# A change to a kernel

A Trainium2 kernel in Tile for eight cores. Each change is traced through the code before it is run; then its result is given, and at the end why.

## The inputs

From the reference program:

~~~python
kernel_name = 'mk_conv_attn_hybrid_d2_conv_nhwc96_b0d37e'
~~~

The reference program's inputs, by name, type and shape, before any split over the cores:

~~~text
x: bfloat16 [4, 64, 64, 96]
L0_conv_ln_gamma: bfloat16 [96]
L0_conv_ln_beta: bfloat16 [96]
L0_conv_W_in: bfloat16 [96, 4896]
L0_conv_b_in: bfloat16 [4896]
L0_conv_W_out: bfloat16 [96, 96]
L0_conv_b_out: bfloat16 [96]
L1_attn_Wqkv: bfloat16 [96, 288]
L1_attn_bqkv: bfloat16 [288]
L1_attn_Wff: bfloat16 [96, 96]
L1_attn_bff: bfloat16 [96]
L1_ffn_W1: bfloat16 [384, 96]
L1_ffn_b1: bfloat16 [384]
L1_ffn_W2: bfloat16 [96, 384]
L1_ffn_b2: bfloat16 [96]
~~~

## The kernel

This version passes the check below.

~~~python
import numpy as np
import ml_dtypes
import concourse.bass as bass
from concourse import mybir
from concourse.libnrt import get_dma_mask_from_physical, logical_to_physical_core_id
from concourse.libnrt import PhysicalAddress
BF = mybir.dt.bfloat16
F32 = mybir.dt.float32
F16 = mybir.dt.float16
U16 = mybir.dt.uint16
AL = mybir.AluOpType
AF = mybir.ActivationFunctionType
ET = mybir.EngineType
LNEXP = "natural_log_exp_and_others"
SIGMOID = "sigmoid_and_others"
NU = 24
PLAN = ((0, 2, 0, 0, 128), (2, 4, 1, 0, 128), (4, 6, 2, 0, 128), (6, 7, 3, 0, 64), (7, 8, 3, 64, 64))
ONE_BF2 = float(np.array([1, 1], ml_dtypes.bfloat16).view(np.float32)[0])
ONE_HF2 = float(np.array([1, 1], np.float16).view(np.float32)[0])
C = 96
H = 48
T = 4096
CH = 512
NCH = T // CH
NG = 4
GRP = 512
MAGIC = float(3 * 2 ** 30)
def input_shard_spec():
    return {"x": (("core_a", "core_b"), None, None, None)}
def _tables():
    bf = np.zeros((128, 128 + 144 + 96 + 96 + 64 + 96 + 64 * 12), np.float32)
    off = {}
    pos = 0
    def put(name, arr):
        nonlocal pos
        off[name] = (pos, arr.shape[0], arr.shape[1])
        bf[: arr.shape[0], pos:pos + arr.shape[1]] = arr
        pos += arr.shape[1]
    put("ident", np.eye(128, dtype=np.float32))
    ind = np.zeros((128, 144), np.float32)
    for cg in range(3):
        for p in range(128):
            ind[p, cg * 48 + cg * 16 + p // 8] = 1.0
    put("ind", ind)
    j = -1.0 / 96.0
    jhi = float(np.float32(j).astype(ml_dtypes.bfloat16))
    put("jhi", np.full((96, 96), jhi, np.float32))
    put("jlo", np.full((96, 96), j - jhi, np.float32))
    oh = np.zeros((96, 64), np.float32)
    for k in range(8):
        oh[:, k * 8 + k] = 1.0
    put("oh", oh)
    hm = np.zeros((96, 96), np.float32)
    for h in range(6):
        hm[h * 16:(h + 1) * 16, h * 16:(h + 1) * 16] = 16.0
    put("hm", hm)
    sel = np.zeros((8, 8 * 96), np.float32)
    for k in range(8):
        sel[k, k * 96:(k + 1) * 96] = 1.0
    put("sel", sel)
    f = np.zeros((96, 288), np.float32)
    f[:, 0:96] = np.eye(96) - 1.0 / 96.0
    for c in range(96):
        g = c // 3
        f[g * 3:(g + 1) * 3, 96 + c] = 1.0 / 3.0
    f[:, 192:288] = np.eye(96)
    return bf.astype(ml_dtypes.bfloat16), off, f
def kernel(tc, ins, outs):
    nc = tc.nc
    out = outs[0]
    x = ins["x"]
    tab, off, ftab = _tables()
    tab_d = nc.inline_tensor(tab, name="tab_bf")
    ftab_d = nc.inline_tensor(ftab, name="tab_f32")
    one_d = (nc.inline_tensor(np.ones((1, T), ml_dtypes.bfloat16), name="one_bf"),
             nc.inline_tensor(np.ones((1, T), np.float16), name="one_hf"))
    W_in, b_in = ins["L0_conv_W_in"], ins["L0_conv_b_in"]
    with (
        tc.sbuf_pool(name="const", bufs=1) as cp,
        tc.sbuf_pool(name="work", bufs=2) as wp,
    ):
        yo = cp.tile([H, NG * GRP], BF, name="yo")
        s1o = cp.tile([C, C], BF, name="s1o")
        gath = [cp.tile([128, 8, 384], BF, name="gath%d" % g) for g in range(NG)]
        with tc.manual_schedule():
            work = body(nc, tc, ins, out, x, tab, off, tab_d, ftab_d, one_d, W_in, b_in,
                        cp, wp, yo, s1o, gath)
            next(work)
            with tc.collective(
                replica_groups=[list(range(8))],
                shared_outs=[yo[:], s1o[:], *[g[:] for g in gath]],
                sems=6 + NG,
            ) as cc:
                try:
                    work.send(cc)
                except StopIteration:
                    pass
def peer(arm, rank):
    logical = arm.logical - arm.logical % 8 + rank
    phys = logical_to_physical_core_id(logical, arm.node_id_4)
    pa = PhysicalAddress.from_phys(phys, node_id=arm.node_id_4)
    return pa, get_dma_mask_from_physical(arm.pa.phys, phys)
def body(nc, tc, ins, out, x, tab, off, tab_d, ftab_d, one_d, W_in, b_in,
         cp, wp, yo, s1o, gath):
    nc.scalar.preload_act_table_set(LNEXP)
    ones = cp.tile([128, 512], BF, name="ones")
    nc.vector.memset(ones[:].bitcast(F32), ONE_BF2)
    tabs = cp.tile([128, tab.shape[1]], BF, name="tabs")
    nc.sync.dma_start(out=tabs[:, 0:128], in_=tab_d[:, 0:128])
    xt = cp.tile([128, 8, 4, C], BF, name="xt")
    xv = x.rearrange("b h w c -> (b h w) c").rearrange("(m p j) c -> p m j c", p=128, j=4)
    for i, eng in enumerate((nc.scalar, nc.sync, nc.scalar, nc.sync)):
        eng.dma_start(out=xt[:, 2 * i:2 * i + 2], in_=xv[:, 2 * i:2 * i + 2])
    nc.scalar.dma_start(out=tabs[:, 128:], in_=tab_d[:, 128:])
    ftabs = cp.tile([C, 288], F32, name="ftabs")
    nc.gpsimd.dma_start(out=ftabs[:], in_=ftab_d[:, :])
    gamb = cp.tile([C, 1], BF, name="gamb")
    nc.gpsimd.dma_start(out=gamb[:], in_=ins["L0_conv_ln_gamma"].rearrange("(n o) -> n o", o=1))
    betab = cp.tile([C, 1], BF, name="betab")
    nc.gpsimd.dma_start(out=betab[:], in_=ins["L0_conv_ln_beta"].rearrange("(n o) -> n o", o=1))
    def K(name):
        o, r, n = off[name]
        return tabs[0:r, o:o + n]
    ident = K("ident")
    i96 = ident[0:C, 0:C]
    hb_sp = nc.sync.partition_id() % 2
    hb_pe = nc.tensor.partition_id() % 2
    NW = 3 * H + 3 * 768
    W = cp.tile([C + 1, NW], BF, name="W")
    Wn = cp.tile([128, NW], F16, name="Wn")
    nc.vector.memset(Wn[C:128, :].bitcast(F32), 0.0)
    b_in2 = b_in.rearrange("(o n) -> o n", o=1)
    big_in = W_in[:, 3 * C:].rearrange("c (k n) -> c k n", k=3)
    big_b = b_in2[:, 3 * C:].rearrange("c (k n) -> c k n", k=3)
    for base, dst in ((2 * C, 0), (0, H)):
        nc.sync.dma_start(out=W[0:C, dst:dst + H], in_=W_in[:, bass.ds(hb_sp * H + base, H)])
        nc.sync.dma_start(out=W[C:C + 1, dst:dst + H], in_=b_in2[:, bass.ds(hb_sp * H + base, H)])
    Wv = W[:, 3 * H:].rearrange("c (k n) -> c k n", k=3)
    nc.sync.dma_start(out=Wv[0:C], in_=big_in[:, :, bass.ds(hb_sp * 768, 768)])
    nc.sync.dma_start(out=Wv[C:C + 1], in_=big_b[:, :, bass.ds(hb_sp * 768, 768)])
    nc.sync.dma_start(out=W[0:C, 2 * H:3 * H], in_=W_in[:, bass.ds(hb_sp * H + C, H)])
    nc.sync.dma_start(out=W[C:C + 1, 2 * H:3 * H], in_=b_in2[:, bass.ds(hb_sp * H + C, H)])
    AO, BO, CO = 3 * H, 3 * H + 768, 3 * H + 1536
    xT = cp.tile([128, T], BF, name="xT")
    xn = cp.tile([128, T], F16, name="xn")
    nc.vector.memset(xT[C:128, :].bitcast(F32), ONE_BF2)
    ua = cp.tile([128, NG * GRP], BF, name="ua")
    w1 = cp.tile([128, 3, C], BF, name="w1")
    nc.gpsimd.dma_start(out=w1[:], in_=ins["L1_ffn_W1"].rearrange("(b p) c -> p b c", p=128))
    w2 = cp.tile([C, 384], BF, name="w2")
    nc.gpsimd.dma_start(out=w2[:], in_=ins["L1_ffn_W2"][:, :])
    b1 = cp.tile([128, 3, 1], BF, name="b1")
    nc.gpsimd.dma_start(out=b1[:], in_=ins["L1_ffn_b1"].rearrange("(b p o) -> p b o", p=128, o=1))
    b2 = cp.tile([128, C], BF, name="b2")
    nc.gpsimd.dma_start(out=b2[:], in_=ins["L1_ffn_b2"].rearrange("(o n) -> o n", o=1).to_broadcast([128, C]))
    Ib = cp.tile([128, C], BF, name="Ib")
    nc.vector.memset(Ib[C:128, :], 0.0)
    nc.gpsimd.dma_start(out=Ib[0:C, :], in_=tab_d[0:C, 0:C])
    nc.gpsimd.dma_start(out=Ib[C:C + 1, :], in_=ins["L0_conv_b_out"].rearrange("(o n) -> o n", o=1))
    Wqkv = cp.tile([128, 288], BF, name="Wqkv")
    nc.vector.memset(Wqkv[C:128, :], 0.0)
    nc.gpsimd.dma_start(out=Wqkv[0:C, :], in_=ins["L1_attn_Wqkv"][:, :])
    nc.gpsimd.dma_start(out=Wqkv[C:C + 1, :], in_=ins["L1_attn_bqkv"].rearrange("(o n) -> o n", o=1))
    Wff = cp.tile([C, C], BF, name="Wff")
    nc.gpsimd.dma_start(out=Wff[:], in_=ins["L1_attn_Wff"][:, :])
    bff = cp.tile([1, C], BF, name="bff")
    nc.gpsimd.dma_start(out=bff[:], in_=ins["L1_attn_bff"].rearrange("(o n) -> o n", o=1))
    nc.gpsimd.memset(xn[C:128, :].bitcast(F32), ONE_HF2)
    nc.gpsimd.memset(ua[C:128, :].bitcast(F32), ONE_BF2)
    for g in gath:
        nc.gpsimd.memset(g[:].rearrange("p a b -> p (a b)").bitcast(F32), 0.0)
    cc = yield
    Wo = cp.tile([H, 2, C], BF, name="Wo")
    nc.sync.dma_start(out=Wo[:, 0, :], in_=ins["L0_conv_W_out"][bass.ds(hb_sp * H, H), :])
    nc.sync.dma_start(out=Wo[:, 1, :], in_=ins["L0_conv_W_out"][bass.ds(H - hb_sp * H, H), :])
    eps = cp.tile([128, 2], F32, name="eps")
    nc.vector.memset(eps[:, 0:1], 1e-5)
    nc.vector.memset(eps[:, 1:2], 1e-3)
    du = cp.tile([C, T + 1], F16, name="du")
    nc.vector.memset(du[:, 0:1], 0.0)
    gd = cp.tile([H, T], F16, name="gd")
    ysb = [cp.tile([H, 2, 4 * p[4]], BF, name="ysb%d" % i) for i, p in enumerate(PLAN)]
    xo = cp.tile([128, NG * GRP], BF, name="xo")
    t_tok = cp.tile([128, NG, 4, C], F32, name="t_tok")
    u_tok = [cp.tile([128, PLAN[i][4] // 32, C + 1], BF, name="u_tok%d" % i) for i in range(len(PLAN))]
    for u in u_tok:
        nc.gpsimd.memset(u[:, :, C:C + 1], 1.0)
    M = cp.tile([128, C], BF, name="M")
    nc.vector.memset(M[C:128, :], 0.0)
    W1T = cp.tile([C, 3, 128], F16, name="W1T")
    W2T = cp.tile([128, 3, C], F16, name="W2T")
    b1f = cp.tile([128, 3], F32, name="b1f")
    b2h = cp.tile([128, C], F16, name="b2h")
    WqT = cp.tile([C, C + 1], BF, name="WqT")
    s1 = cp.tile([C, C], BF, name="s1")
    n1 = cp.tile([C, C], BF, name="n1")
    e97 = cp.tile([1, C + 1], BF, name="e97")
    nc.vector.memset(e97[:], 0.0)
    nc.vector.memset(e97[:, C:C + 1], 1.0)
    def q_mul(ap16):
        u = ap16.bitcast(U16)
        nc.vector.tensor_scalar(u, u, MAGIC, MAGIC, AL.add, AL.subtract)
    def moments(src, name):
        n = src.shape[1]
        bs = wp.tile([128, n, 6], F32, name=name + "b")
        mv = wp.tile([128, n, 2], F32, name=name + "m")
        for q in range(n):
            nc.vector.bn_stats(bs[:, q, :], src[:, q, :])
        for q in range(n):
            nc.vector.bn_aggr(mv[:, q, :], bs[:, q, :])
        return mv
    def rstd(mv, name):
        n = mv.shape[1]
        lv = wp.tile([128, n], F32, name=name + "l")
        nc.scalar.activation(lv[:], mv[:, :, 1], AF.Ln, bias=eps[:, 0:1])
        r = wp.tile([128, n], F32, name=name + "r")
        nc.scalar.activation(r[:], lv[:], AF.Exp, scale=-0.5)
        return r
    def center(dst, src, mv, r):
        for q in range(src.shape[1]):
            nc.vector.tensor_scalar(dst[:, q, :], src[:, q, :], mv[:, q, 0:1], r[:, q:q + 1], AL.subtract, AL.mult)
    idh = cp.tile([128, 128], F16, name="idh")
    nc.gpsimd.tensor_copy(idh[:], ident)
    Gs = cp.tile([C + 1, C + 1], F16, name="Gs")
    Hs = cp.tile([C + 1, C], BF, name="Hs")
    with (
        tc.psum_pool(name="psb", bufs=2) as psb,
        tc.psum_pool(name="psm", bufs=1) as psm,
    ):
        scan_phase(**{k: v for k, v in locals().items()})
    with tc.psum_pool(name="pst", bufs=1) as pst:
        tail_phase(**{k: v for k, v in locals().items() if k not in ("psb", "psm")})
def scan_phase(nc, tc, cc, ins, cp, wp, psb, psm, yo, s1o, xt, K, ident, i96, hb_pe, W, AO, BO, CO,
               gamb, betab, Wn, NW, Wo, Ib, Wqkv, Wff, bff, w1, w2, b1, b2, eps, ones, xT, xn, ua, du, gd, ysb, xo, t_tok, u_tok,
               M, W1T, W2T, b1f, b2h, WqT, s1, n1, e97, q_mul, moments, rstd, center, Gs, Hs, ftabs, hb_sp, **_):
    def big(shape, dt, name):
        return psb.tile(shape, dt, name=name, tag="big")
    def misc(shape, name, dt=F32):
        return psm.tile(shape, dt, name=name, tag="misc", bufs=2)
    def warm(n):
        p = misc([128, CH], "warm")
        for _ in range(n):
            nc.tensor.matmul(p[:], ones[:, 0:128], ones[:], start=True, stop=True)
    fold = cp.tile([C + 1, C + 1], F16, name="fold")
    gamf = cp.tile([C, 1], F32, name="gamf")
    nc.vector.memset(fold[C:C + 1, :], 0.0)
    nc.vector.memset(fold[C:C + 1, C:C + 1], 1.0)
    sv = cp.tile([C, 1], F32, name="sv")
    cen = cp.tile([128, C], F16, name="cen")
    nc.vector.memset(cen[C:128, :], 0.0)
    nc.vector.tensor_copy(cen[0:C, :], ftabs[:, 0:96])
    nc.vector.tensor_copy(gamf[:], gamb[:])
    nc.vector.tensor_scalar(fold[0:C, 0:C], ftabs[:, 0:96], gamf[:], None, AL.mult)
    nc.vector.tensor_copy(fold[0:C, C:C + 1], betab[:])
    warm(7)
    bst = cp.tile([C, 8, 6], F32, name="bst")
    for m in range(8):
        tp = big([C, 4, 128], BF, "tp") if m % 2 else misc([C, 4, 128], "tp", BF)
        for j in range(4):
            nc.tensor.transpose(tp[:, j, :], xt[:, m, j, :], ident)
        nc.vector.bn_stats(bst[:, m, :], tp[:].rearrange("c j p -> c (j p)"))
        nc.scalar.copy(xT[0:C, m * CH:(m + 1) * CH].rearrange("c (p j) -> c j p", j=4), tp[:])
    nc.sync.dma_start(out=xo[:].rearrange("c (k h w) -> c k h w", h=1, w=256),
                      in_=xT[:].rearrange("c (k h w) -> c k h w", h=2, w=256)[:, :, bass.ds(hb_sp, 1), :])
    folded = []
    def fold_mm(i):
        e0, e1 = i * CH, min(NW, (i + 1) * CH)
        q = misc([C + 1, CH], "wfold") if i % 3 < 2 else psm.tile([C + 1, CH], F32, name="wfy", tag="y", bufs=1)
        nc.tensor.matmul(q[:, 0:e1 - e0], fold[:], W[:, e0:e1], start=True, stop=True)
        folded.append((Wn[0:C + 1, e0:e1], q[:, 0:e1 - e0]))
    st = cp.tile([C, 8], F32, name="st")
    gs = psm.tile([C, 2], F32, name="gs", tag="kv", bufs=1)
    fold_mm(0)
    warm(4)
    nc.scalar.copy(*folded[0])
    nc.vector.bn_aggr(st[:, 0:2], bst[:].rearrange("c a b -> c (a b)"))
    nc.vector.scalar_tensor_tensor(st[:, 1:2], st[:, 0:1], st[:, 0:1], st[:, 1:2], AL.mult, AL.add)
    nc.tensor.matmul(gs[:], ftabs[:, 96:192], st[:, 0:2], start=True, stop=True)
    nc.vector.tensor_copy(st[:, 2:4], gs[:])
    nc.vector.scalar_tensor_tensor(st[:, 4:5], st[:, 2:3], st[:, 2:3], st[:, 3:4], AL.mult, AL.subtract)
    nc.scalar.activation(st[:, 5:6], st[:, 4:5], AF.Ln, bias=eps[0:C, 0:1], scale=-1.0)
    nc.scalar.activation(sv[:], st[:, 5:6], AF.Exp, scale=-0.5)
    for i in (1, 2):
        fold_mm(i)
    warm(5)
    nc.vector.tensor_copy(*folded[1])
    for i in range(4):
        sl = slice(2 * i * CH, (2 * i + 2) * CH)
        nc.vector.tensor_scalar(xn[0:C, sl], xT[0:C, sl], st[:, 2:3], sv[:], AL.subtract, AL.mult)
    sel = K("sel").rearrange("p (a b) -> p a b", a=8)
    oh = K("oh").rearrange("p (a b) -> p a b", a=8)
    vs = psm.tile([8, CH], F32, name="vs", tag="kv", bufs=1)
    sqs = []
    def square_sum(i):
        for j in range(2):
            m = 2 * i + j
            nc.tensor.matmul(vs[:], oh[:, m, :], sqs[i][:, j, :], start=(m == 0), stop=(m == 7))
    for i in range(4):
        zp = big([C, 2, CH], F32, "zp")
        for j in range(2):
            m = 2 * i + j
            nc.tensor.matmul(zp[:, j, :], cen[:], xn[:, m * CH:(m + 1) * CH], start=True, stop=True)
        sq = wp.tile([C, 2, CH], BF, name="sq")
        if i == 2:
            zs = wp.tile([C, 2, CH], F16, name="zs", bufs=1)
            nc.vector.tensor_copy(zs[:], zp[:])
            nc.vector.tensor_tensor(sq[:], zs[:], zs[:], AL.mult)
        else:
            nc.scalar.activation(sq[:], zp[:], AF.Square)
        sqs.append(sq)
        if i == 1:
            nc.vector.tensor_copy(*folded[2])
            fold_mm(3)
            warm(1)
        elif i == 2:
            fold_mm(4)
        if i:
            square_sum(i - 1)
    warm(1)
    square_sum(3)
    warm(6)
    lv = wp.tile([8, CH], F32, name="lv", bufs=1)
    nc.scalar.activation(lv[:], vs[:], AF.Ln, bias=eps[0:8, 1:2], scale=1.0 / 96.0)
    rf = wp.tile([8, CH], F16, name="rf", bufs=1)
    nc.scalar.activation(rf[:], lv[:], AF.Exp, scale=-0.5)
    nc.scalar.preload_act_table_set(SIGMOID)
    nc.vector.tensor_copy(*folded[3])
    nc.vector.tensor_copy(*folded[4])
    w1h = cp.tile([128, 3, C], F16, name="w1h")
    w1b = cp.tile([128, 3, C], BF, name="w1b")
    w2h = cp.tile([C, 384], F16, name="w2h")
    w2b = cp.tile([C, 384], BF, name="w2b")
    b1h = cp.tile([128, 3], F16, name="b1h")
    for h_, o_ in ((w1h[:], w1[:]), (w2h[:], w2[:]), (b1h[:], b1[:, :, 0]), (b2h[:], b2[:])):
        nc.vector.tensor_copy(h_, o_)
    for h_ in (w1h, w2h, b1h, b2h):
        q_mul(h_[:])
    nc.vector.tensor_copy(w1b[:], w1h[:])
    nc.vector.tensor_copy(w2b[:], w2h[:])
    nc.vector.tensor_copy(b1f[:], b1h[:])
    def weights(b):
        tp = misc([C, 128], "tw1", BF)
        nc.tensor.transpose(tp[:], w1b[:, b, :], ident)
        tp2 = misc([128, C], "tw2", BF)
        nc.tensor.transpose(tp2[:], w2b[:, b * 128:(b + 1) * 128], i96)
        yield
        nc.scalar.copy(W1T[:, b, :], tp[:])
        nc.scalar.copy(W2T[:, b, :], tp2[:])
    def wq():
        tq = misc([C, C + 1], "tq", BF)
        nc.tensor.transpose(tq[:], Wqkv[0:C + 1, 0:C], ident[0:C + 1, 0:C + 1])
        yield
        nc.scalar.copy(WqT[:], tq[:])
    def scale(m):
        sl = slice(m * CH, (m + 1) * CH)
        rb = misc([C, CH], "rb") if m % 4 not in (2, 3) else psm.tile([C, CH], F32, name="rb", tag=("y", "kv")[m % 4 - 2], bufs=1)
        nc.tensor.matmul(rb[:], sel[:, m, :], rf[:], start=True, stop=True)
        yield
        nc.vector.tensor_tensor(xn[0:C, sl], xn[0:C, sl], rb[:], AL.mult)
    def delta(m):
        sl = slice(m * CH, (m + 1) * CH)
        dup = misc([C, CH], "dup")
        nc.tensor.matmul(dup[:], Wn[:, 0:C], xn[:, sl], start=True, stop=True)
        yield
        nc.scalar.copy(du[:, m * CH + 1:(m + 1) * CH + 1], dup[:])
    def gate(m):
        sl = slice(m * CH, (m + 1) * CH)
        gp = misc([H, CH], "gp")
        nc.tensor.matmul(gp[:], Wn[:, C:C + H], xn[:, sl], start=True, stop=True)
        yield
        gsb[m] = wp.tile([H, CH], F16, name="gsb")
        nc.scalar.activation(gsb[m][:], gp[:], AF.Sigmoid)
    def gate_mul(m):
        yield
        sl = slice(m * CH, (m + 1) * CH)
        nc.vector.tensor_tensor(gd[:, sl], gsb[m][:], du[0:H, m * CH + 1:(m + 1) * CH + 1], AL.mult)
    rows, gsb = {}, {}
    def spread(m):
        yield
        c0 = m * CH
        dbc = wp.tile([128, 3, CH], F16, name="dbc")
        ubc = wp.tile([128, 3, CH], F16, name="ubc")
        for cg in range(3):
            nc.sync.dma_start(out=dbc[:, cg, :],
                              in_=du[cg * 16:(cg + 1) * 16, c0:c0 + CH].rearrange("(a o) t -> a o t", o=1).to_broadcast([16, 8, CH]))
            nc.sync.dma_start(out=ubc[:, cg, :],
                              in_=du[H + cg * 16:H + (cg + 1) * 16, c0 + 1:c0 + 1 + CH].rearrange("(a o) t -> a o t", o=1).to_broadcast([16, 8, CH]))
        rows[m] = dbc, ubc
    ind = K("ind").rearrange("p (a b) -> p a b", a=3)
    a_s, b_s, c_s, ap_, bp_, g_, cg_, yp_ = ({} for _ in range(8))
    groups = ((AO, "pa", a_s, 3), (BO, "pb", b_s, 3), (CO, "pc", c_s, 4))
    def proj(k, which):
        m, cg = divmod(k, 3)
        c0 = m * CH
        for base, name, dst, bufs in groups[which]:
            p = big([128, 2, CH], F32, name)
            for sh in range(2):
                o = base + cg * 256 + sh
                nc.tensor.matmul(p[:, sh, :], Wn[:, o:o + 255:2], xn[:, c0:c0 + CH], start=True, stop=True)
            dst[k] = wp.tile([128, 2, CH], F16, name=name + "s", bufs=bufs)
            nc.scalar.copy(dst[k][:], p[:])
    def mul_a(k):
        m, cg = divmod(k, 3)
        ap_[k] = wp.tile([128, 2, CH], F16, name="ap_")
        nc.vector.tensor_tensor(ap_[k][:], a_s.pop(k)[:], rows[m][0][:, cg:cg + 1, :].to_broadcast([128, 2, CH]), AL.mult)
    def mul_b(k, eng=nc.gpsimd):
        m, cg = divmod(k, 3)
        bp_[k] = wp.tile([128, 2, CH], F16, name="bp_", bufs=3)
        eng.tensor_tensor(bp_[k][:], b_s.pop(k)[:], rows[m][1][:, cg:cg + 1, :].to_broadcast([128, 2, CH]), AL.mult)
    def scan(k, sh):
        if sh == 0:
            g_[k] = wp.tile([128, 2, CH], BF, name="g%d" % (k % 3))
        init = 0.0 if k < 3 else g_[k - 3][:, sh, CH - 1:CH]
        nc.vector.tensor_tensor_scan(g_[k][:, sh, :], ap_[k][:, sh, :], bp_[k][:, sh, :], init, AL.mult, AL.add)
    def mul_c(k, sh=None):
        if sh is not None:
            if sh == 0:
                cg_[k] = wp.tile([128, 2, CH], BF, name="cgp", bufs=4)
            nc.vector.tensor_tensor(cg_[k][:, sh, :], c_s[k][:, sh, :], g_[k][:, sh, :], AL.mult)
            return
        cg_[k] = wp.tile([128, 2, CH], BF, name="cgp", bufs=4)
        eng = nc.vector if k % 3 == 0 or k >= NU - 2 else nc.gpsimd
        eng.tensor_tensor(cg_[k][:], c_s.pop(k)[:], g_[k][:], AL.mult)
    def total(k):
        m, cg = divmod(k, 3)
        if cg == 0:
            yp_[m] = psm.tile([H, CH], F32, name="yp", tag="y", bufs=1)
        for sh in range(2):
            nc.tensor.matmul(yp_[m][:], ind[:, cg, :], cg_[k][:, sh, :],
                             start=(cg == 0 and sh == 0), stop=(cg == 2 and sh == 1))
    def finish(m):
        c0 = m * CH
        i = next(i for i, p in enumerate(PLAN) if p[0] <= m < p[1])
        o = (m - PLAN[i][0]) * 256
        nc.vector.tensor_tensor(ysb[i][:, :, o:o + 256],
                                yp_[m][:].rearrange("c (h w) -> c h w", h=2),
                                gd[:, c0:c0 + CH].rearrange("c (h w) -> c h w", h=2), AL.mult)
    def send(i):
        yield
        k0, k1 = PLAN[i][0:2]
        for arm in tc.SwitchCoreId([ET.Pool], n=128):
            r = arm.logical % 8
            pa, mask = peer(arm, r ^ 1)
            cc.remote_dma(yo[:, k0 * 256:k1 * 256], ysb[i][:, 1 - r % 2, :], remote_sem=cc.sems[i],
                          pid=pa.pnc, routing_id=pa.rid, dma_engine_mask=mask)
    def arrive(i):
        yield
        k0, k1 = PLAN[i][0:2]
        cc.wait_inc(cc.sems[i], 16, acquire=[yo[:, k0 * 256:k1 * 256]])
    gram = [None]
    parts = {}
    def post_sum(i):
        k0, k1, grp, p0, rows = PLAN[i]
        n = rows // 32
        tp = parts[i, "tp"] = misc([128, n, C], "tps")
        for q in range(n):
            c0, c1 = k0 * 256 + q, k1 * 256
            nc.tensor.matmul(tp[:, q, :], xo[:, c0:c1:n], Ib[:], start=True, stop=False)
            nc.tensor.matmul(tp[:, q, :], ysb[i][:, bass.ds(hb_pe, 1), q::n], Wo[:, 0, :], start=False, stop=False)
            nc.tensor.matmul(tp[:, q, :], yo[:, c0:c1:n], Wo[:, 1, :], start=False, stop=True)
        yield
        parts[i, "mv"] = moments(tp, "pu%d" % n)
        if n == 4:
            nc.scalar.copy(t_tok[:, grp], tp[:])
        else:
            th = wp.tile([128, n, C], F32, name="th")
            nc.scalar.copy(th[:], tp[:])
            nc.sync.dma_start(out=t_tok[p0:p0 + rows, grp].rearrange("p (e q) c -> p e (q c)", e=2),
                              in_=th[:].rearrange("p q c -> p (q c)"))
    def post_rstd(i):
        yield
        parts[i, "r"] = rstd(parts[i, "mv"], "pu%d" % (PLAN[i][4] // 32))
    def post_norm(i):
        yield
        center(u_tok[i][:, :, 0:C], parts[i, "tp"], parts[i, "mv"], parts[i, "r"])
    def post_bias(i):
        yield
        mv, r = parts[i, "mv"], parts[i, "r"]
        parts[i, "b"] = b = wp.tile([128, 4], F32, name="nmr")
        nc.vector.scalar_tensor_tensor(b[:], mv[:, :, 0], -1.0, r[:], AL.mult, AL.mult)
    def post_scale(i):
        yield
        for q in range(4):
            nc.scalar.activation(u_tok[i][:, q, 0:C], parts[i, "tp"][:, q, :], AF.Identity,
                                 bias=parts[i, "b"][:, q:q + 1], scale=parts[i, "r"][:, q:q + 1])
    def post_gram(i):
        if gram[0] is None:
            gram[0] = psm.tile([C + 1, C + 1], F32, name="gram", tag="kv", bufs=1)
        n = PLAN[i][4] // 32
        for q in range(n):
            nc.tensor.matmul(gram[0][:], u_tok[i][:, q, :], u_tok[i][:, q, :],
                             start=(i == 0 and q == 0), stop=(i == len(PLAN) - 1 and q == n - 1))
        yield
    def post_turn(i):
        grp, p0, n = PLAN[i][2:]
        ut = misc([C, n // 32, 128], "ut", BF)
        for q in range(n // 32):
            nc.tensor.transpose(ut[:, q, :], u_tok[i][:, q, 0:C], ident)
        yield
        dst = ua[0:C, grp * GRP:(grp + 1) * GRP].rearrange("c (q p) -> c q p", q=4)
        if n == 128:
            nc.scalar.copy(dst, ut[:])
        else:
            for e in range(2):
                nc.scalar.copy(dst[:, 2 * e:2 * e + 2, p0:p0 + n], ut[:, :, e::2])
    jobs = {}
    def at(slot, fn, *args):
        jobs.setdefault(slot, []).append((fn, args))
    def table():
        yield
        nc.scalar.preload_act_table_set(LNEXP)
    for m in range(2, 8):
        at(2 * m - 3, delta, m)
        at(3 * m - 3, spread, m)
    for m, slot in enumerate((2, 4, 6, 8, 10, 11, 12, 12)):
        at(slot, gate, m)
        at(slot + 1, gate_mul, m)
    at(13, table)
    for b in range(3):
        at(20 + b // 2, weights, b)
    at(21, wq)
    late = (send, arrive, post_sum, post_rstd, post_norm, post_gram, post_turn)
    early = (send, arrive, post_sum, post_rstd, post_bias, post_scale, post_gram, post_turn)
    for i, slots in enumerate(((10, 11, 12, 13, 14, 15, 16, 17), (14, 15, 16, 17, 18, 19, 20, 21),
                               (20, 21, 22, 23, 23, 24, 25), (22, 22, 23, 24, 24, 25), (23, 24, 25, 26, 27, 28))):
        for s, fn in zip(slots, early if i < 2 else late):
            at(s, fn, i)
    def run(fn, *args):
        for _ in fn(*args):
            pass
    heads = [scale(m) for m in range(8)]
    for m in (0, 1):
        next(heads[m])
    next(heads[0], None)
    run(delta, 0)
    for m in (2, 3):
        next(heads[m])
    for m in (1, 2, 3):
        next(heads[m], None)
    run(spread, 0)
    proj(0, slice(0, 2))
    next(heads[4])
    next(heads[4], None)
    run(delta, 1)
    run(spread, 1)
    proj(0, slice(2, 3))
    proj(1, slice(0, 2))
    for m in (6, 7, 5):
        next(heads[m])
    proj(1, slice(2, 3))
    mul_a(0)
    mul_b(0, nc.vector)
    last = max(jobs)
    sums = {}
    for j in range(NU - 2):
        sums.setdefault(min(j + 3, max(j + 2, NU - 2)), []).append(j)
    NEED = {"weights": 2}
    NEED.update(dict.fromkeys(("gate_mul", "post_bias", "post_scale", "spread", "send", "arrive", "post_rstd", "post_norm", "post_gram", "table"), 0))
    for k in range(last + 1):
        if k + 2 < NU:
            proj(k + 2, slice(0, 1))
        for j in sums.get(k, ()):
            total(j)
        now = []
        for fn, args in jobs.get(k, ()):
            need = NEED.get(fn.__name__, 1)
            while now and sum(n for _, n in now) + need > 2:
                next(now.pop(0)[0], None)
            job = fn(*args)
            next(job, None)
            now.append((job, need))
        if k + 2 < NU:
            proj(k + 2, slice(1, 3))
        if k < NU:
            scan(k, 0)
        if k < 2:
            for m in ((6, 7), (5,))[k]:
                next(heads[m], None)
        if k + 1 < NU:
            mul_b(k + 1, nc.vector if k == 0 else nc.gpsimd)
            mul_a(k + 1)
        if k == NU - 1:
            mul_c(k - 1)
            total(k - 1)
            mul_c(k, 0)
        if k < NU:
            scan(k, 1)
        if 0 <= k - 1 < NU - 2:
            mul_c(k - 1)
        for j in sums.get(k, ()):
            if j % 3 == 2:
                finish(j // 3)
        if k == NU - 1:
            mul_c(k, 1)
            total(k)
            finish(7)
        for job, _ in now:
            next(job, None)
    nc.scalar.mul(Gs[:], gram[0][:], 1.0 / 64.0)
    hp = misc([C + 1, C], "hp")
    nc.tensor.matmul(hp[:], Gs[:], Wqkv[0:C + 1, C:2 * C], start=True, stop=True)
    nc.scalar.copy(Hs[:], hp[:])
    sp = misc([C, C], "sp")
    nc.tensor.matmul(sp[:], Wqkv[0:C + 1, 2 * C:3 * C], Hs[:], start=True, stop=True)
    nc.vector.tensor_tensor(s1[:], sp[:], K("hm"), AL.mult)
    for arm in tc.SwitchCoreId([ET.Pool], n=128):
        pa, mask = peer(arm, (arm.logical % 8) ^ 1)
        cc.remote_dma(s1o[:], s1[:], remote_sem=cc.sems[5], pid=pa.pnc, routing_id=pa.rid, dma_engine_mask=mask)
    for i in (3, 4):
        run(post_turn, i)
    cc.wait_inc(cc.sems[5], 16, acquire=[s1o[:]])
    n1p = misc([C, C], "n1p")
    nc.tensor.matmul(n1p[:], s1[:], Wff[:], start=True, stop=False)
    nc.tensor.matmul(n1p[:], s1o[:], Wff[:], start=False, stop=True)
    nc.vector.tensor_copy(n1[:], n1p[:])
    mp = misc([C + 1, C], "mp")
    nc.tensor.matmul(mp[:], WqT[:], n1[:], start=True, stop=False)
    nc.tensor.matmul(mp[:], e97[:], bff[:], start=False, stop=True)
    nc.vector.tensor_copy(M[0:C + 1, :], mp[:])
def tail_phase(nc, tc, cc, out, cp, wp, pst, gath, t_tok, ua, M, W1T, W2T, b1f, b2h, idh,
               q_mul, moments, rstd, center, **_):
    ov = out.rearrange("b h w c -> b (h w c)").rearrange("b (k h q e) -> b k h q e", k=8, h=2, q=64)
    def group(grp):
        hold = {}
        def attend():
            t2p = pst.tile([128, 4, C], F32, name="t2p", bufs=2)
            for q in range(4):
                o = grp * GRP + q * 128
                nc.tensor.matmul(t2p[:, q, :], ua[:, o:o + 128], M[:], start=True, stop=True)
            t2 = hold["t2"] = wp.tile([128, 4, C], F32, name="t2", bufs=4)
            nc.vector.tensor_tensor(t2[:], t2p[:], t_tok[:, grp], AL.add)
            hold["mv"] = moments(t2, "fu")
        def normal():
            r = rstd(hold["mv"], "fu")
            xk = hold["xk"] = wp.tile([128, 4, C], F16, name="xk")
            center(xk, hold["t2"], hold["mv"], r)
            q_mul(xk[:])
        def turn():
            xp = pst.tile([C, 4, 128], F16, name="xp")
            for q in range(4):
                nc.tensor.transpose(xp[:, q, :], hold["xk"][:, q, :], idh[:])
            hold["xq"] = wp.tile([C, GRP], F16, name="xq")
            nc.scalar.copy(hold["xq"][:].rearrange("c (q p) -> c q p", q=4), xp[:])
        def hidden():
            h1 = wp.tile([128, 3, GRP], F16, name="h1", tag="ubc")
            h2 = hold["h2"] = wp.tile([128, 3, GRP], F16, name="h2", tag="dbc")
            for b in range(3):
                hp = pst.tile([128, GRP], F32, name="hp", bufs=3)
                nc.tensor.matmul(hp[:], W1T[:, b, :], hold["xq"][:], start=True, stop=True)
                nc.scalar.copy(h1[:, b, :], hp[:])
                if b > 0:
                    nc.vector.tensor_scalar(h2[:, b, :], h1[:, b, :], b1f[:, b:b + 1], 0.0, AL.add, AL.max)
            nc.scalar.activation(h2[:, 0, :], h1[:, 0, :], AF.Relu, bias=b1f[:, 0:1])
            q_mul(h2[:])
        def final():
            h2 = hold["h2"]
            yq = pst.tile([128, 4, C], F32, name="yq", bufs=2)
            for q in range(4):
                for b in range(3):
                    nc.tensor.matmul(yq[:, q, :], h2[:, b, q * 128:(q + 1) * 128], W2T[:, b, :],
                                     start=(b == 0), stop=(b == 2))
            y1 = wp.tile([128, 4, C], F16, name="y1")
            nc.scalar.copy(y1[:], yq[:])
            y2 = wp.tile([128, 4, C], F16, name="y2")
            nc.vector.tensor_tensor(y2[:], y1[:], b2h[:, None, :].to_broadcast([128, 4, C]), AL.add)
            fin = gath[grp][:, 0, :]
            nc.vector.tensor_tensor(fin.rearrange("p (a b) -> p a b", a=4), hold["t2"][:], y2[:], AL.add)
        return attend, normal, turn, hidden, final
    def ship(grp):
        sem = cc.sems[6 + grp]
        for arm in tc.SwitchCoreId([ET.Pool], n=128):
            r = arm.logical % 8
            if r == 0:
                cnt = 0
                for s in range(1, 8):
                    ps = logical_to_physical_core_id(arm.logical + s, arm.node_id_4)
                    cnt += bin(get_dma_mask_from_physical(ps, arm.pa.phys)).count("1")
                cc.wait_inc(sem, cnt, acquire=[gath[grp][:]])
            else:
                pa, mask = peer(arm, 0)
                cc.remote_dma(gath[grp][:, r, :], gath[grp][:, 0, :], remote_sem=sem,
                              pid=pa.pnc, routing_id=pa.rid, dma_engine_mask=mask)
        for kk in range(2):
            for h in range(2):
                nc.sync.dma_start(out=ov[:, 2 * grp + kk, h].rearrange("b q e -> q b e"),
                                  in_=gath[grp][kk * 64:(kk + 1) * 64, h:8:2, :])
    stages = [group(grp) for grp in range(NG)]
    for step in range(NG + 4):
        for lag in (3, 4, 2, 1, 0):
            grp = step - lag
            if 0 <= grp < NG:
                stages[grp][lag]()
        if step >= 4:
            ship(step - 4)
~~~

## The check

Each version is built for the chip and then run in the instruction-level simulator with its race detector on. The run must end, and the outputs must be finite and agree with the reference within bounds. A version can fail by a data race, a semaphore race, a deadlock, NaN or inf, wrong values, a read of memory that it has not written, or a refusal by the build. The simulator fills memory that was never written with NaN and refuses most reads of bytes that still belong to an earlier tile. Tile gives a tile its slot at its first write; tiles of one tag take their slots in the order in which the code first writes them, while other ready work may be reordered; a deadlock over slots is found when the kernel is built. The race detector takes semaphore waits and drains, with what follows from them, as order. Queue order serves between TensorE's matmuls and transposes, except in the row-tile case below; on another engine it does not order a compute instruction's write after an earlier compute instruction's read, whatever the distance. It also counts as data races, when nothing orders them, two engines on one PSUM bank and 32-partition quadrant, reads included; two matmuls from different row tiles of one tiling mode into one bank and quadrant; and two Pool instructions in which different Q7 cores both read or both write the same 16 partitions, the cores being counted from each operand's start partition. A wait on an engine's compute instruction covers its earlier compute instructions. Most reads of SBUF or PSUM bytes last written under another tensor's name are refused, padding included.

## Change 1, to the kernel above

~~~diff
--- before.py
+++ after.py
@@ -300,9 +300,9 @@
         for j in range(2):
             m = 2 * i + j
             nc.tensor.matmul(zp[:, j, :], cen[:], xn[:, m * CH:(m + 1) * CH], start=True, stop=True)
-        sq = wp.tile([C, 2, CH], BF, name="sq")
+        sq = wp.tile([C, 2, CH], BF, name="sq", tag="ap_")
         if i == 2:
-            zs = wp.tile([C, 2, CH], F16, name="zs", bufs=1)
+            zs = wp.tile([C, 2, CH], F16, name="zs", tag="bp_", bufs=3)
             nc.vector.tensor_copy(zs[:], zp[:])
             nc.vector.tensor_tensor(sq[:], zs[:], zs[:], AL.mult)
         else:
@@ -388,7 +388,7 @@
         rows[m] = dbc, ubc
     ind = K("ind").rearrange("p (a b) -> p a b", a=3)
     a_s, b_s, c_s, ap_, bp_, g_, cg_, yp_ = ({} for _ in range(8))
-    groups = ((AO, "pa", a_s, 3), (BO, "pb", b_s, 3), (CO, "pc", c_s, 4))
+    groups = ((AO, "pa", a_s, 4), (BO, "pb", b_s, 4), (CO, "pc", c_s, 6))
     def proj(k, which):
         m, cg = divmod(k, 3)
         c0 = m * CH
@@ -415,10 +415,10 @@
     def mul_c(k, sh=None):
         if sh is not None:
             if sh == 0:
-                cg_[k] = wp.tile([128, 2, CH], BF, name="cgp", bufs=4)
+                cg_[k] = wp.tile([128, 2, CH], BF, name="cgp", bufs=5)
             nc.vector.tensor_tensor(cg_[k][:, sh, :], c_s[k][:, sh, :], g_[k][:, sh, :], AL.mult)
             return
-        cg_[k] = wp.tile([128, 2, CH], BF, name="cgp", bufs=4)
+        cg_[k] = wp.tile([128, 2, CH], BF, name="cgp", bufs=5)
         eng = nc.vector if k % 3 == 0 or k >= NU - 2 else nc.gpsimd
         eng.tensor_tensor(cg_[k][:], c_s.pop(k)[:], g_[k][:], AL.mult)
     def total(k):
@@ -521,7 +521,7 @@
     at(21, wq)
     late = (send, arrive, post_sum, post_rstd, post_norm, post_gram, post_turn)
     early = (send, arrive, post_sum, post_rstd, post_bias, post_scale, post_gram, post_turn)
-    for i, slots in enumerate(((10, 11, 12, 13, 14, 15, 16, 17), (14, 15, 16, 17, 18, 19, 20, 21),
+    for i, slots in enumerate(((10, 11, 12, 13, 14, 15, 16, 17), (15, 16, 17, 18, 19, 20, 21, 22),
                                (20, 21, 22, 23, 23, 24, 25), (22, 22, 23, 24, 24, 25), (23, 24, 25, 26, 27, 28))):
         for s, fn in zip(slots, early if i < 2 else late):
             at(s, fn, i)
@@ -548,17 +548,18 @@
     for m in (6, 7, 5):
         next(heads[m])
     proj(1, slice(2, 3))
+    proj(2, slice(0, 3))
     mul_a(0)
     mul_b(0, nc.vector)
     last = max(jobs)
     sums = {}
     for j in range(NU - 2):
-        sums.setdefault(min(j + 3, max(j + 2, NU - 2)), []).append(j)
+        sums.setdefault(min(j + (4 if j < 13 else 3), max(j + 2, NU - 2)), []).append(j)
     NEED = {"weights": 2}
     NEED.update(dict.fromkeys(("gate_mul", "post_bias", "post_scale", "spread", "send", "arrive", "post_rstd", "post_norm", "post_gram", "table"), 0))
     for k in range(last + 1):
-        if k + 2 < NU:
-            proj(k + 2, slice(0, 1))
+        if k + 3 < NU:
+            proj(k + 3, slice(0, 1))
         for j in sums.get(k, ()):
             total(j)
         now = []
@@ -569,8 +570,8 @@
             job = fn(*args)
             next(job, None)
             now.append((job, need))
-        if k + 2 < NU:
-            proj(k + 2, slice(1, 3))
+        if k + 3 < NU:
+            proj(k + 3, slice(1, 3))
         if k < NU:
             scan(k, 0)
         if k < 2:
@@ -627,19 +628,19 @@
             for q in range(4):
                 o = grp * GRP + q * 128
                 nc.tensor.matmul(t2p[:, q, :], ua[:, o:o + 128], M[:], start=True, stop=True)
-            t2 = hold["t2"] = wp.tile([128, 4, C], F32, name="t2", bufs=4)
+            t2 = hold["t2"] = wp.tile([128, 4, C], F32, name="t2", tag="pcs", bufs=6)
             nc.vector.tensor_tensor(t2[:], t2p[:], t_tok[:, grp], AL.add)
             hold["mv"] = moments(t2, "fu")
         def normal():
             r = rstd(hold["mv"], "fu")
-            xk = hold["xk"] = wp.tile([128, 4, C], F16, name="xk")
+            xk = hold["xk"] = wp.tile([128, 4, C], F16, name="xk", tag="g0")
             center(xk, hold["t2"], hold["mv"], r)
             q_mul(xk[:])
         def turn():
             xp = pst.tile([C, 4, 128], F16, name="xp")
             for q in range(4):
                 nc.tensor.transpose(xp[:, q, :], hold["xk"][:, q, :], idh[:])
-            hold["xq"] = wp.tile([C, GRP], F16, name="xq")
+            hold["xq"] = wp.tile([C, GRP], F16, name="xq", tag="gsb")
             nc.scalar.copy(hold["xq"][:].rearrange("c (q p) -> c q p", q=4), xp[:])
         def hidden():
             h1 = wp.tile([128, 3, GRP], F16, name="h1", tag="ubc")
@@ -659,9 +660,9 @@
                 for b in range(3):
                     nc.tensor.matmul(yq[:, q, :], h2[:, b, q * 128:(q + 1) * 128], W2T[:, b, :],
                                      start=(b == 0), stop=(b == 2))
-            y1 = wp.tile([128, 4, C], F16, name="y1")
+            y1 = wp.tile([128, 4, C], F16, name="y1", tag="g1")
             nc.scalar.copy(y1[:], yq[:])
-            y2 = wp.tile([128, 4, C], F16, name="y2")
+            y2 = wp.tile([128, 4, C], F16, name="y2", tag="g2")
             nc.vector.tensor_tensor(y2[:], y1[:], b2h[:, None, :].to_broadcast([128, 4, C]), AL.add)
             fin = gath[grp][:, 0, :]
             nc.vector.tensor_tensor(fin.rearrange("p (a b) -> p a b", a=4), hold["t2"][:], y2[:], AL.add)
~~~

### Trace

1. The hunks in order.
- `sq` moves to tag `ap_`, and `zs` to tag `bp_` with `bufs=3`.
- `groups`: `pas` and `pbs` go from 3 to 4 slots, `pcs` from 4 to 6.
- `cgp` goes from 4 to 5 slots, at both of its calls.
- Plan entry 1 runs at slots 15..22 instead of 14..21.
- `proj(2, slice(0, 3))` enters the prelude; `sums` delays `total(j)` to j+4 for j<13; in the loop `proj(k + 2)` becomes `proj(k + 3)`, in both halves.
- Tail: `t2` goes to tag `pcs` (6), `xk` to `g0`, `xq` to `gsb`, `y1` to `g1`, `y2` to `g2`.

2. Space per partition. Added: pas 2, pbs 2, pcs 4, cgp 2, together 10 KiB. Removed: sq 4, zs 2, t2 6, xk 1.5, xq 2, y1 and y2 3, together 18.5 KiB. Every borrower fits its slot: `sq` and `zs` are 2 KiB in 2 KiB slots, `t2` is 1.5 KiB in 2 KiB, `xk`/`y1`/`y2` are 768 B in 2 KiB, `xq` is 1 KiB like `gsb`. SBUF use falls.

3. Does a borrower read bytes that it did not write? `sq` and `zs` are written and read as `[C, 2, CH]`, wholly. Later `ap_` and `bp_` tiles are written over 128 partitions before the scan. `t2` is written whole by one add; `center` writes all four q of `xk` before `q_mul`; `xq`, `y1` and `y2` are written by whole-tile operations. `xq` needs 96 partitions where `gsb` has 48, but a tile's bytes are reserved on all partitions. No stale byte is read.

4. Are the borrowed slots released? The four `sq` tiles use two slots, as before, and each is read by `square_sum(i)`. `zs` is read by the multiply right after it. Both finish before `mul_a(0)` needs a slot. In the tail, the last `g` readers (`mul_c(23)`) and the last `c_s` readers come before `ship`, and `M` needs the whole scan's Gram matrix, so nothing in the scan waits on a tail tile. `t2` lives from lag 0 to lag 4; NG is 4, so at most four of six slots are in use. `xk`, `xq`, `y1` and `y2` keep two slots each.

5. Projection slots. At iteration k, `proj(k+3)` writes pas while k+1 and k+2 are live (`mul_a(k)` ran in trip k-1): three of four. pbs is alike. For pcs, `mul_c(k-1)` runs later in trip k, so k-1..k+3 are live: five of six. Trip 0 holds a_s 1, 2, 3 and c_s 0..3. Trip 20 issues `proj(23)`; later trips issue none. Indices 0..23 are each projected once.

6. Are the projection's inputs ready? `proj(2)` and `proj(3)` read xn chunks 0 and 1, both scaled in the prelude. `proj(6)` at k=3 needs chunk 2, scaled in the prelude. `proj(15)` at k=12 needs chunk 5, whose head finishes at k=1; chunks 6 and 7 finish at k=0. Closed.

7. `sums` by hand: j=0→4, 1→5, 2→6, 11→15, 12→16, 13→16, 14→17, 18→21, 19→22, 20→22, 21→23; 22 and 23 are handled at k=23. `finish(0)` is at 6 and j=3 starts the next `yp` at 7; `finish(3)` is at 15 and j=12 follows at 16; `finish(6)` is at 22 and j=21 starts at 23. The single `y` slot always passes from a finished group to the next. The other `y` users, `wfy` of `fold_mm(2)` and `rb` for m=2 and 6, end by k=0, before k=4. Each total follows its `mul_c`: j=13 is multiplied at k=14 and summed at 16. At the `mul_c(k-1)` of trip k, the cgp tiles k-3..k-1 are live, within five.

8. Does `send` leave before `finish`? `send(0)` is at slot 10 and `finish(1)` (j=5) is at 9. `finish(3)` is now at 15, and `send(1)` is at 15. `send` yields first with need 0. The other jobs of slot 15 are `spread(6)` and `post_scale(0)`, also need 0, so no early pop occurs. The closing `for job, _ in now` comes after the `finish` loop, so the DMA reads finished `ysb[1]`. The later plans keep their finish times: `finish(5)` at 20, `finish(6)` at 22, `finish(7)` at 23.

9. Plan 1 moved by one: `post_sum(1)` at 17, `post_scale(1)` at 20. Slot 17 also has `post_turn(0)`: 1+1 misc, within two. Gram order is 16, 21, 24, 25, 28, so start and stop stay on the first and last. Slot 22 has `post_turn(1)` and `post_sum(2)`, two misc.

10. Slot 20 is harder. `weights(0)` and `weights(1)` are registered first and each writes two misc tiles, while `tps` of plan 1 still holds one of the two misc slots until `post_scale(1)` at that trip's end. NEED does not count the held tile. Is this a cycle? TensorE writes tw1(0) into the free slot, then tw2(0) must wait. In code order, `nc.scalar.copy(W1T[:, b, :], tp[:])` comes after both transposes but depends on tw1(0) alone. ScalarE reaches it without tw2(0): the copies ahead of it on ScalarE, such as pas of `proj(23)`, take matmuls issued earlier on TensorE. It frees tw1's slot, tw2(0) takes that one, its copy frees it, and `weights(1)` repeats the pattern. Then `post_scale(1)` runs.

11. That relies on slots coming from a free pool and on ScalarE advancing while TensorE is blocked. The original prelude already needs the second: `fold_mm(3)` and `fold_mm(4)` both take misc (3%3=0, 4%3=1), then `warm(1)` takes a third misc tile, while `nc.vector.tensor_copy(*folded[3])` comes later in the code. So global code order is not imposed. If slots instead rotated strictly, tw2(0) would need the slot of `tps` and ScalarE's W2T copy would stand ahead of `post_scale(1)`; even then, ready work may be reordered, and `post_scale(1)` depends on nothing in weights. What `manual_schedule` fixes is not printed, so some risk remains.

12. Slot 21 (`weights(2)`, `wq`, `arrive(2)`, `post_gram(1)`) comes after the release. The changed operands keep their engines, dtypes and PSUM banks, and no semaphore count changes, so neither a new bank conflict nor a new semaphore race appears.

13. Weighing: steps 2 to 9 close. The riskiest access is tw2(0) in slot 20, closed by the copy of W1T, which frees a misc slot independently of `post_scale(1)`. The forecast is a pass, with a slot deadlock at build as the main alternative.

Verdict before the run: it passes the check (chance of passing: 73 in 100).

### Result

The version deadlocked.

~~~text
concourse.bass_interp.DeadlockException: Deadlock detected!
Tile tw2_1475 (needed by I-1476, InstMatmult from kernel.py::345) is waiting for a slot of tag 'misc' of pool 'psm' (bufs=2); all of that tag's slots are held by tps_1348, tw1_1473.
If the tiles on a line above must be live at the same time, raise bufs= for their tag or give some of them another tag.
Core 0, ins I-1478, InstMatmult from kernel.py::399 deadlocked waiting for instruction I-1476, InstMatmult from kernel.py::345 to start in instruction I-1478
Core 0, ins I-1479, InstMatmult from kernel.py::399 deadlocked waiting for instruction I-1478, InstMatmult from kernel.py::399 to start in instruction I-1479
Core 0, ins I-1481, InstTensorCopy from kernel.py::401 deadlocked waiting for instruction I-1478, InstMatmult from kernel.py::399 to complete in instruction I-1481
Core 0, ins I-1481, InstTensorCopy from kernel.py::401 deadlocked waiting for instruction I-1479, InstMatmult from kernel.py::399 to complete in instruction I-1481
Core 0, ins I-1483, InstMatmult from kernel.py::399 deadlocked waiting for instruction I-1478, InstMatmult from kernel.py::399 to start in instruction I-1483
Core 0, ins I-1486, InstTensorCopy from kernel.py::401 deadlocked waiting for instruction I-1484, InstMatmult 
~~~

## Trying a fix

In trip 20 `weights(1)` first makes `weights(0)` issue its copies, then takes `tw1_1473`; its `tw2_1475` (I-1476, line 345) finds both `misc` slots held by that tile and `tps_1348`, plan 1's. The W1T copy that frees tw1 is issued only at trip end, on ScalarE behind the `pb` and `pc` copies of `proj(23)`. I-1481 (line 401) needs matmuls I-1478 and I-1479 (line 399), queued on TensorE behind I-1476: a cycle. Step 10 looked only at the `pas` copy. `post_scale(1)`, which frees tps, is also at trip end. The plan line moved it from 19 to 20. The message is cut at I-1484. A repair must read tps out before slot 20, yet leave `send(1)` at 15, after `finish(3)`. Sharing slot 19 between bias and scale does both; the other plans need no change.

~~~diff
--- before.py
+++ after.py
@@ -522,5 +522,5 @@
     late = (send, arrive, post_sum, post_rstd, post_norm, post_gram, post_turn)
     early = (send, arrive, post_sum, post_rstd, post_bias, post_scale, post_gram, post_turn)
-    for i, slots in enumerate(((10, 11, 12, 13, 14, 15, 16, 17), (15, 16, 17, 18, 19, 20, 21, 22),
+    for i, slots in enumerate(((10, 11, 12, 13, 14, 15, 16, 17), (15, 16, 17, 18, 19, 19, 20, 21),
                                (20, 21, 22, 23, 23, 24, 25), (22, 22, 23, 24, 24, 25), (23, 24, 25, 26, 27, 28))):
         for s, fn in zip(slots, early if i < 2 else late):
~~~

The scale activations now end trip 19, ahead of both weights jobs, so tw1 and tw2 have the two misc slots. Bias is registered before scale, so its tile is written first. Gram and turn return to slots 20 and 21, where the passing kernel had them; slot 21's misc needs are popped as before. Send still follows `finish(3)`. The remaining risk is a later fault in the borrowed tags or longer projection lead, whose counts close. Chance of passing: 88 in 100.

The patched version passed the check.

The run confirms that releasing `tps` a trip earlier ends the deadlock, though the patched version was not run on a chip. The patch cures the fault and takes back the one-trip shift of plan 1's scale, gram and turn only; its steps from `send(1)`, in slot 15, to `post_bias(1)`, in slot 19, keep the shift. "A repair must read tps out before slot 20" is too strong: both `weights` jobs could instead move from slot 20 to a slot after the release.

## Why change 1 failed

The deciding rule, from code and message: the instruction that releases a slot must not stand in its engine's order behind work that waits, directly or through another engine's queue, for that slot. Before the change `post_scale(1)` ran in slot 19, so no `tps` was held when the `weights` jobs began. The `while now` budget counts only a trip's own unfinished jobs and gave no protection once it moved.

On a chip. The build stops while the instructions are being ordered, so no program exists and nothing reaches a chip.

The trace in hindsight. Step 10 found the right slot and the uncounted `tps`, then closed it with "its copy frees it, and `weights(1)` repeats the pattern". It does not. `weights(0)` is resumed by the `while now` pop, but `weights(1)` has no later job with a need above 0 in slot 20, so the closing `for job, _ in now` resumes it. Running `now` by hand for the second job too would have shown this.

Step 11 leaned on the prelude, where the `folded[3]` copy sits on VectorE with nothing before it waiting for the blocked TensorE work; here the releasing copy shares ScalarE with dependent projection copies. Its fallback, that `post_scale(1)` could be reordered ahead, was assumed under `tc.manual_schedule()`, and the result did not bear it out. Step 13 names tw2(0) as the riskiest access; that one does close, but the tile that blocked is tw2(1), which the step never weighs. The space, projection and `sums` steps, 2, 5 and 7, hold, and the patched version keeps what they describe.

To carry over. When a hand-scheduled job that holds a PSUM slot is moved by a trip, recount the tag's live tiles in every trip it now spans, including tiles that the budget does not count. For every job in that trip, the last one too, check whether the copy that frees its slot is issued before or after other work on that engine that waits for the blocked TensorE instruction.
